# Edge phase of the GNN kernel: VectorE builds one-hot batches a full group ahead, and carry selection moves to a later point in the group

A Trainium2 kernel in raw Bass, reviewed for correctness before it was run.

## The reference

~~~python
import numpy as np
import jax
import jax.numpy as jnp
def _softmax(x, axis=-1):
    return jax.nn.softmax(x, axis=axis)
def _gelu(x):
    return jax.nn.gelu(x, approximate=True)
def _silu(x):
    return jax.nn.silu(x)
def _sigmoid(x):
    return jax.nn.sigmoid(x)
def _layernorm(x, axis=-1, eps=1e-05):
    m = jnp.mean(x, axis=axis, keepdims=True)
    v = jnp.var(x, axis=axis, keepdims=True)
    return (x - m) / jnp.sqrt(v + eps)
def _scatter_add(tgt, idx, src, axis=0):
    return tgt.at[idx].add(src)
def _segment_sum(src, seg, n):
    return jax.ops.segment_sum(src, seg, n)
kernel_name = 'mk_gnn_resnorm_d1_gnn_r8_697fc6'
def setup_inputs(seed: int=0):
    np.random.seed(seed)
    _w = jnp.asarray
    def _rec_inputs():
        import jax
        import jax.numpy as jnp
        _gk = jax.random.key(seed)
        x = -0.0003713 + 1 * jax.random.normal(jax.random.fold_in(_gk, 1), (6250, 256), jnp.float32)
        src = jax.random.randint(jax.random.fold_in(_gk, 2), (100000,), 0, 6250, jnp.int32)
        dst = jax.random.randint(jax.random.fold_in(_gk, 3), (100000,), 0, 6250, jnp.int32)
        _o = jnp.argsort(dst, stable=True)
        src = src[_o]
        dst = dst[_o]
        return (x, src, dst)
    x, src, dst = _rec_inputs()
    def _L0_gnn_setup():
        import jax, jax.numpy as jnp
        import numpy as np
        import math
        N_NODES = 6250
        N_EDGES = 200000
        C = 256
        H = 8
        HD = C // H
        def _layernorm(x, g, b, eps=1e-05):
            mu = jnp.mean(x, axis=-1, keepdims=True)
            var = jnp.mean(jnp.square(x - mu), axis=-1, keepdims=True)
            return (x - mu) * jax.lax.rsqrt(var + eps) * g + b
        key = jax.random.key(seed)
        ks = jax.random.split(key, 16)
        s = 0.02
        d = {'feat': jax.random.normal(ks[0], (N_NODES, C), jnp.float32), 'edge_src': jax.random.randint(ks[1], (N_EDGES,), 0, N_NODES), 'edge_dst': jax.random.randint(ks[2], (N_EDGES,), 0, N_NODES), 'Wq': jax.random.normal(ks[3], (C, C), jnp.float32) * s, 'bq': jnp.zeros((C,), jnp.float32), 'Wk': jax.random.normal(ks[4], (C, C), jnp.float32) * s, 'bk': jnp.zeros((C,), jnp.float32), 'Wv': jax.random.normal(ks[5], (C, C), jnp.float32) * s, 'bv': jnp.zeros((C,), jnp.float32), 'Wp': jax.random.normal(ks[6], (C, C), jnp.float32) * s, 'bp': jnp.zeros((C,), jnp.float32), 'ln_g': jnp.ones((C,), jnp.float32), 'ln_b': jnp.zeros((C,), jnp.float32), 'W1': jax.random.normal(ks[7], (4 * C, C), jnp.float32) * s, 'b1': jnp.zeros((4 * C,), jnp.float32), 'W2': jax.random.normal(ks[8], (C, 4 * C), jnp.float32) * s, 'b2': jnp.zeros((C,), jnp.float32)}
        return d
    _L0_gnn_all = _L0_gnn_setup()
    _L0_gnn_in = {k: v for k, v in _L0_gnn_all.items() if k in ('Wq', 'bq', 'Wk', 'bk', 'Wv', 'bv', 'Wp', 'bp', 'ln_g', 'ln_b', 'W1', 'b1', 'W2', 'b2')}
    del _L0_gnn_all
    return {'x': x, 'src': src, 'dst': dst, 'L0_gnn_Wq': _L0_gnn_in['Wq'], 'L0_gnn_bq': _L0_gnn_in['bq'], 'L0_gnn_Wk': _L0_gnn_in['Wk'], 'L0_gnn_bk': _L0_gnn_in['bk'], 'L0_gnn_Wv': _L0_gnn_in['Wv'], 'L0_gnn_bv': _L0_gnn_in['bv'], 'L0_gnn_Wp': _L0_gnn_in['Wp'], 'L0_gnn_bp': _L0_gnn_in['bp'], 'L0_gnn_ln_g': _L0_gnn_in['ln_g'], 'L0_gnn_ln_b': _L0_gnn_in['ln_b'], 'L0_gnn_W1': _L0_gnn_in['W1'], 'L0_gnn_b1': _L0_gnn_in['b1'], 'L0_gnn_W2': _L0_gnn_in['W2'], 'L0_gnn_b2': _L0_gnn_in['b2']}
def reference(x, src, dst, L0_gnn_Wq, L0_gnn_bq, L0_gnn_Wk, L0_gnn_bk, L0_gnn_Wv, L0_gnn_bv, L0_gnn_Wp, L0_gnn_bp, L0_gnn_ln_g, L0_gnn_ln_b, L0_gnn_W1, L0_gnn_b1, L0_gnn_W2, L0_gnn_b2):
    import jax
    import jax.numpy as jnp
    def _L0_gnn_ref(feat, edge_src, edge_dst, Wq, bq, Wk, bk, Wv, bv, Wp, bp, ln_g, ln_b, W1, b1, W2, b2):
        import jax, jax.numpy as jnp
        import numpy as np
        import math
        N_NODES = 6250
        N_EDGES = 200000
        C = 256
        H = 8
        HD = C // H
        def _layernorm(x, g, b, eps=1e-05):
            mu = jnp.mean(x, axis=-1, keepdims=True)
            var = jnp.mean(jnp.square(x - mu), axis=-1, keepdims=True)
            return (x - mu) * jax.lax.rsqrt(var + eps) * g + b
        n = feat.shape[0]
        q = (feat @ Wq.T + bq).reshape(n, H, HD)
        k = (feat @ Wk.T + bk).reshape(n, H, HD)
        v = (feat @ Wv.T + bv).reshape(n, H, HD)
        score = jnp.einsum('ehd,ehd->eh', q[edge_dst], k[edge_src])
        score = jnp.clip(score / math.sqrt(HD), -10.0, 10.0)
        smax = jax.ops.segment_max(score, edge_dst, num_segments=n)
        smax = jnp.where(jnp.isfinite(smax), smax, 0.0)
        ex = jnp.exp(score - smax[edge_dst])
        den = jax.ops.segment_sum(ex, edge_dst, num_segments=n)
        alpha = ex / den[edge_dst]
        wv = jax.ops.segment_sum(alpha[:, :, None] * v[edge_src], edge_dst, num_segments=n).reshape(n, C)
        y = wv @ Wp.T + bp
        x = feat + y
        h = _layernorm(x, ln_g, ln_b)
        h = jax.nn.gelu(h @ W1.T + b1, approximate=False) @ W2.T + b2
        return x + h
    x = _layernorm(x + _L0_gnn_ref(x, src, dst, L0_gnn_Wq, L0_gnn_bq, L0_gnn_Wk, L0_gnn_bk, L0_gnn_Wv, L0_gnn_bv, L0_gnn_Wp, L0_gnn_bp, L0_gnn_ln_g, L0_gnn_ln_b, L0_gnn_W1, L0_gnn_b1, L0_gnn_W2, L0_gnn_b2), axis=-1)
    return x
_drawn_inputs = setup_inputs
def setup_inputs(seed=0):
    import zlib
    import numpy as np
    out = dict(_drawn_inputs(seed))
    spreads = {'L0_gnn_bq': (0.0, 0.8),
     'L0_gnn_bk': (0.0, 0.8),
     'L0_gnn_bv': (0.0, 0.504),
     'L0_gnn_bp': (0.0, 0.1),
     'L0_gnn_ln_g': (1.0, 0.6),
     'L0_gnn_ln_b': (0.0, 0.8),
     'L0_gnn_b1': (0.0, 0.485),
     'L0_gnn_b2': (0.0, 0.1)}
    factors = {'L0_gnn_Wq': 8.0, 'L0_gnn_Wk': 8.0, 'L0_gnn_Wv': 4.196, 'L0_gnn_Wp': 2.694}
    for name, (base, spread) in spreads.items():
        noise = np.random.default_rng([zlib.crc32(name.encode()), seed]).standard_normal(out[name].shape)
        drawn = base * np.exp(spread * noise) if base else spread * noise
        out[name] = jnp.asarray(drawn.astype(out[name].dtype))
    for name, factor in factors.items():
        out[name] = (out[name] * factor).astype(out[name].dtype)
    return out
~~~

## The kernel before

This version passed the check below.

~~~python
import concourse.bass as bass
from concourse import mybir
from contextlib import ExitStack
P = 128
NODES, EDGES, C, H = 6250, 100000, 256, 8
HD = C // H
HIDDEN = 4 * C
TILES_PER_BATCH = 4
BATCHES_PER_GROUP = 3
TPG = TILES_PER_BATCH * BATCHES_PER_GROUP
EDGE_TILES = -(-EDGES // P)
GROUPS = -(-EDGE_TILES // TPG)
GROUPS += GROUPS % 2
BATCHES = GROUPS * BATCHES_PER_GROUP
SLOTS = 2 * BATCHES_PER_GROUP
TURNS = GROUPS // 2
ACC = C + H
TB = 125
NODE_TILES = NODES // TB
SB_TILES = 2
SB = TB * SB_TILES
SUPERBLOCKS = NODE_TILES // SB_TILES
KC = C // P
FC = HIDDEN // P
CLIP = 10.0
SCALE = float(HD) ** -0.5
EPS = 1e-5
NEWTON = 4
ROOT_STEPS = 4 + 3 * NEWTON
ROOT_MAGIC = float(0x5F3759DF)
NO_NODE = 1 << 20
def gnn_program(nc, xT, x, w_qkvT, b_qkv, wpT, bp, ln_gb, w1T, b1, w2T, b2, edge_src, edge_dst, bases, out):
    f32, bf16, i32 = mybir.dt.float32, mybir.dt.bfloat16, mybir.dt.int32
    ALU, ACT, AX = mybir.AluOpType, mybir.ActivationFunctionType, mybir.AxisListType
    kv_dram = nc.dram_tensor("kv_rows", [NODES, 2 * C], f32).ap()
    q_dram = nc.dram_tensor("q_parts", [NODES + P, 3 * C], bf16).ap()
    agg_dram = nc.dram_tensor("agg_rows", [NODES + P, ACC], f32).ap()
    ctx = ExitStack()
    with ctx:
        def sb(name, shape, dt=f32):
            return ctx.enter_context(nc.sbuf_tensor(name, shape, dt))
        def sem(name):
            return ctx.enter_context(nc.semaphore(name))
        iota_row = sb("iota_row", [P, P])
        iota_col = sb("iota_col", [P, 1])
        ident = sb("ident", [P, P])
        zeros16 = sb("zeros16", [P, 3 * C], bf16)
        wqkv_sb = sb("wqkv_sb", [P, KC, 3 * C])
        bqkv_sb = sb("bqkv_sb", [P, 3 * C])
        wp_sb = sb("wp_sb", [P, KC, C])
        w1_sb = sb("w1_sb", [P, KC, HIDDEN])
        w2_sb = sb("w2_sb", [P, FC, C])
        bp_sb = sb("bp_sb", [P, C])
        b2_sb = sb("b2_sb", [P, C])
        lngb_sb = sb("lngb_sb", [P, KC, 2])
        b1_sb = sb("b1_sb", [P, FC])
        bases_sb = sb("bases_sb", [1, GROUPS], i32)
        xT_sb = sb("xT_sb", [P, 2, KC, TB])
        q_full = sb("q_full", [P, 2, C])
        q_rest = sb("q_rest", [P, 2, 2, C])
        q_out = sb("q_out", [P, 2, 3 * C], bf16)
        kv_out = sb("kv_out", [P, 2, 2 * C])
        src_sb = sb("src_sb", [P, 2, TPG], i32)
        dst_sb = sb("dst_sb", [P, 2, TPG + 2], i32)
        dloc = sb("dloc", [P, 2, TPG + 2])
        qwin = sb("qwin", [P, 2, 3 * C], bf16)
        kv = sb("kv", [P, SLOTS, TILES_PER_BATCH, 2 * C])
        onehot = sb("onehot", [P, SLOTS, TILES_PER_BATCH, P])
        onehotT = sb("onehotT", [P, 2, TILES_PER_BATCH * P], bf16)
        prod = sb("prod", [P, 2, TILES_PER_BATCH * C])
        score = sb("score", [P, 2, TILES_PER_BATCH * H])
        clipped = sb("clipped", [P, 2, TILES_PER_BATCH * H])
        ev = sb("ev", [P, BATCHES_PER_GROUP, TILES_PER_BATCH, ACC])
        carry_sel = sb("carry_sel", [P, 2, P])
        acc_sb = sb("acc_sb", [P, 2, ACC])
        agg_in = sb("agg_in", [P, 2, SB_TILES, ACC])
        x_in = sb("x_in", [P, 2, SB_TILES, C])
        den = sb("den", [P, 2, SB_TILES, H])
        rden = sb("rden", [P, 2, SB_TILES, H])
        wv = sb("wv", [P, SB_TILES, C])
        wvT = sb("wvT", [P, SB_TILES, KC, TB])
        x_bp = sb("x_bp", [P, 2, SB_TILES, C])
        x_b2 = sb("x_b2", [P, 2, SB_TILES, C])
        x2 = sb("x2", [P, 2, SB_TILES, C])
        xx = sb("xx", [P, 2, SB_TILES, C])
        hn = sb("hn", [P, SB_TILES, C])
        stats = sb("stats", [P, SB_TILES, 6])
        mv = sb("mv", [P, SB_TILES, 2])
        rstd = sb("rstd", [P, SB_TILES, 5])
        hT = sb("hT", [P, KC, SB])
        hidT = sb("hidT", [P, FC, SB])
        z = sb("z", [P, SB_TILES, C])
        zstats = sb("zstats", [P, SB_TILES, 6])
        zmv = sb("zmv", [P, SB_TILES, 2])
        zrstd = sb("zrstd", [P, SB_TILES, 5])
        y_out = sb("y_out", [P, 2, SB_TILES, C])
        bank = [ctx.enter_context(nc.psum_tensor(f"bank{i}", [P, 512], f32)) for i in range(4)]
        quad = ctx.enter_context(nc.psum_tensor("quad", [P, 4, 512], f32))
        s_w = sem("weights_in")
        s_w3 = sem("weights3_in")
        s_id = sem("ident_steps")
        s_const = sem("constants_ready")
        s_zero = sem("tails_zeroed")
        s_x = [sem(f"xT_in{t}") for t in range(2)]
        s_mm = sem("qkv_done")
        s_qfull = sem("q_biased")
        s_qhi = sem("q_hi_done")
        s_qr1 = sem("q_rest1_done")
        s_qmid = sem("q_mid_done")
        s_qr2 = sem("q_rest2_done")
        s_qlo = sem("q_lo_done")
        s_kvb = sem("kv_biased")
        s_qst = [sem(f"q_stored{t}") for t in range(2)]
        s_kvst = [sem(f"kv_stored{t}") for t in range(2)]
        s_src = [sem(f"src_in{t}") for t in range(2)]
        s_dst = [sem(f"dst_in{t}") for t in range(2)]
        s_qwin = [sem(f"qwin_in{t}") for t in range(2)]
        s_kv = [sem(f"kv_in{t}") for t in range(SLOTS)]
        s_dloc = sem("dloc_ready")
        s_csel = sem("carry_sel_ready")
        s_oh = sem("onehot_ready")
        s_ohT = sem("onehot_transposed")
        s_ohTc = sem("onehotT_copied")
        s_qe = sem("q_rows_ready")
        s_prod = sem("prod_ready")
        s_score = sem("score_ready")
        s_clip = sem("clipped_ready")
        s_exp = sem("exp_ready")
        s_ev = sem("weighted_ready")
        s_acc = sem("batch_summed")
        s_grp = sem("group_summed")
        s_accc = sem("sums_copied")
        s_aggst = sem("sums_stored")
        s3_in = [sem(f"node_rows_in{t}") for t in range(2)]
        s3_den = sem("den_guarded")
        s3_rden = sem("den_inverted")
        s3_wv = sem("wv_ready")
        s3_wvT = sem("wv_transposed")
        s3_wvTc = sem("wvT_copied")
        s3_xbp = sem("x_bp_ready")
        s3_xb2 = sem("x_b2_ready")
        s3_y = sem("y_ready")
        s3_x2 = sem("x2_ready")
        s3_xx = sem("xx_ready")
        s3_st = sem("stats_ready")
        s3_mv = sem("mv_ready")
        s3_rs = sem("rstd_ready")
        s3_hn = sem("hn_ready")
        s3_hTp = sem("h_transposed")
        s3_hT = sem("hT_copied")
        s3_f1 = sem("ffn1_done")
        s3_gelu = sem("gelu_done")
        s3_f2 = sem("ffn2_done")
        s3_z = sem("z_ready")
        s3_zst = sem("zstats_ready")
        s3_zmv = sem("zmv_ready")
        s3_zrs = sem("zrstd_ready")
        s3_out = sem("y_out_ready")
        s3_st_out = [sem(f"out_stored{t}") for t in range(2)]
        block = ctx.enter_context(nc.Block())
        s_gate_pool = sem("gate_pool")
        s_gate_dve = sem("gate_dve")
        def turns(eng, body, count):
            body(0)
            with eng.Fori(1, count - 1) as turn:
                body(turn)
            body(count - 1)
        def exists(n, count):
            return 0 <= n < count if isinstance(n, int) else True
        @block.sync
        def _(sp):
            sp.dma_start(wqkv_sb[:], w_qkvT.rearrange("(k p) n -> p k n", p=P)).then_inc(s_w, 16)
            sp.dma_start(bqkv_sb[:], b_qkv.broadcast_to([P, 3 * C])).then_inc(s_w, 16)
            def load_x(t, turn):
                if exists(turn - 1, NODE_TILES // 2):
                    sp.wait_ge(s_mm, 2 * turn + t - 1)
                sp.dma_start(xT_sb[:, t], xT[:, bass.ds((2 * turn + t) * TB, TB)]
                             .rearrange("(k p) n -> p k n", p=P)).then_inc(s_x[t], 16)
            def store_rows(t, turn):
                row = (2 * turn + t) * TB
                sp.wait_ge(s_qlo, 2 * turn + t + 1)
                sp.dma_start(q_dram[bass.ds(row, TB), :], q_out[0:TB, t]).then_inc(s_qst[t], 16)
                sp.wait_ge(s_kvb, 2 * turn + t + 1)
                sp.dma_start(kv_dram[bass.ds(row, TB), :], kv_out[0:TB, t]).then_inc(s_kvst[t], 16)
            n1 = NODE_TILES // 2
            load_x(0, 0)
            load_x(1, 0)
            sp.dma_start(wp_sb[:], wpT.rearrange("(k p) n -> p k n", p=P)).then_inc(s_w3, 16)
            sp.dma_start(w1_sb[:], w1T.rearrange("(k p) n -> p k n", p=P)).then_inc(s_w3, 16)
            sp.dma_start(w2_sb[:], w2T.rearrange("(k p) n -> p k n", p=P)).then_inc(s_w3, 16)
            sp.dma_start(bp_sb[:], bp.broadcast_to([P, C])).then_inc(s_w3, 16)
            sp.dma_start(b2_sb[:], b2.broadcast_to([P, C])).then_inc(s_w3, 16)
            sp.dma_start(lngb_sb[:], ln_gb).then_inc(s_w3, 16)
            sp.dma_start(b1_sb[:], b1).then_inc(s_w3, 16)
            with sp.Fori(1, n1) as turn:
                for t in range(2):
                    load_x(t, turn)
                for t in range(2):
                    store_rows(t, turn - 1)
            for t in range(2):
                store_rows(t, n1 - 1)
            sp.wait_ge(s_const, 1)
            sp.dma_start(q_dram[NODES:NODES + P, :], zeros16[:]).then_inc(s_zero, 16)
            sp.dma_start(bases_sb[:], bases).then_inc(s_zero, 16)
            sp.wait_ge(s_zero, 32)
            for t in range(2):
                sp.wait_ge(s_qst[t], 16 * n1)
            def load_group(g, t, turn):
                if exists(turn - 1, TURNS):
                    for b in range(BATCHES_PER_GROUP):
                        sp.wait_ge(s_kv[t * BATCHES_PER_GROUP + b], 64 * turn)
                sp.dma_start(src_sb[:, t], edge_src[bass.ds(g, 1), :, :].rearrange("g p n -> (g p) n"))\
                    .then_inc(s_src[t], 16)
                if exists(turn - 1, TURNS):
                    sp.wait_ge(s_dloc, g - 1)
                sp.dma_start(dst_sb[:, t], edge_dst[bass.ds(g, 1), :, :].rearrange("g p n -> (g p) n"))\
                    .then_inc(s_dst[t], 16)
                base = sp.value_load(bases_sb[0:1, bass.ds(g, 1)], min_val=0, max_val=NODES - 1)
                if exists(turn - 1, TURNS):
                    sp.wait_ge(s_qe, BATCHES_PER_GROUP * (g - 1))
                sp.dma_start(qwin[:, t], q_dram[bass.ds(base, P), :]).then_inc(s_qwin[t], 16)
            load_group(0, 0, 0)
            load_group(1, 1, 0)
            with sp.Fori(1, TURNS) as turn:
                for t in range(2):
                    load_group(2 * turn + t, t, turn)
            sp.wait_ge(s_aggst, 16 * GROUPS)
            def load_nodes(t, turn):
                s = 2 * turn + t
                if exists(turn - 1, 1 << 20):
                    sp.wait_ge(s3_wv, s - 1)
                    sp.wait_ge(s3_xb2, s - 1)
                rows = bass.ds(s * SB, SB)
                sp.dma_start(agg_in[0:TB, t], agg_dram[rows, :].rearrange("(a p) n -> p a n", p=TB))\
                    .then_inc(s3_in[t], 16)
                sp.dma_start(x_in[0:TB, t], x[rows, :].rearrange("(a p) n -> p a n", p=TB))\
                    .then_inc(s3_in[t], 16)
            def store_nodes(t, turn):
                s = 2 * turn + t
                sp.wait_ge(s3_out, s + 1)
                sp.dma_start(out[bass.ds(s * SB, SB), :].rearrange("(a p) n -> p a n", p=TB),
                             y_out[0:TB, t]).then_inc(s3_st_out[t], 16)
            load_nodes(0, 0)
            load_nodes(1, 0)
            n3 = SUPERBLOCKS // 2
            with sp.Fori(1, n3) as turn:
                for t in range(2):
                    load_nodes(t, turn)
                    store_nodes(t, turn - 1)
            load_nodes(0, n3)
            store_nodes(0, n3 - 1)
            store_nodes(1, n3 - 1)
            store_nodes(0, n3)
            sp.wait_ge(s3_st_out[0], 16 * (n3 + 1))
            sp.wait_ge(s3_st_out[1], 16 * n3)
        @block.gpsimd
        def _(pool):
            nc.gpsimd.memset(zeros16[:], 0.0).then_inc(s_const, 1)
            nc.gpsimd.iota(iota_row[:], [[1, P]], base=0, channel_multiplier=0,
                           allow_small_or_imprecise_dtypes=True).then_inc(s_const, 1)
            nc.gpsimd.iota(iota_col[:], [[0, 1]], base=0, channel_multiplier=1,
                           allow_small_or_imprecise_dtypes=True).then_inc(s_const, 1)
            nc.gpsimd.memset(ident[:], 0.0).then_inc(s_id, 1)
            nc.gpsimd.memset(carry_sel[:], 0.0).then_inc(s_const, 1)
            nc.gpsimd.memset(acc_sb[:], 0.0).then_inc(s_const, 1)
            pool.wait_ge(s_id, 1)
            nc.gpsimd.affine_select(out=ident[:], in_=ident[:], compare_op=ALU.not_equal, fill=1.0,
                                    base=0, pattern=[[-1, P]], channel_multiplier=1).then_inc(s_const, 1)
            def rest(t, turn):
                n = 2 * turn + t
                pool.wait_ge(s_qhi, n + 1)
                nc.gpsimd.tensor_tensor(q_rest[0:TB, t, 0], q_full[0:TB, t], q_out[0:TB, t, 0:C],
                                        ALU.subtract).then_inc(s_qr1, 1)
                pool.wait_ge(s_qmid, n + 1)
                nc.gpsimd.tensor_tensor(q_rest[0:TB, t, 1], q_rest[0:TB, t, 0], q_out[0:TB, t, C:2 * C],
                                        ALU.subtract).then_inc(s_qr2, 1)
            with pool.Fori(0, NODE_TILES // 2) as turn:
                for t in range(2):
                    rest(t, turn)
            for t in range(2):
                pool.wait_ge(s_kvst[t], 16 * (NODE_TILES // 2))
            def gather(turn):
                for slot in range(SLOTS):
                    t, b = divmod(slot, BATCHES_PER_GROUP)
                    if b == 0:
                        pool.wait_ge(s_src[t], 16 * (turn + 1))
                    if exists(turn - 1, TURNS):
                        pool.wait_ge(s_ev, SLOTS * turn + slot - SLOTS + 1)
                    pool.sem_inc(s_gate_pool, 1)
                    for i in range(TILES_PER_BATCH):
                        col = b * TILES_PER_BATCH + i
                        nc.gpsimd.indirect_dma_start(
                            out=kv[:, slot, i, :], out_offset=None, in_=kv_dram,
                            in_offset=bass.IndirectOffsetOnAxis(ap=src_sb[:, t, col:col + 1], axis=0),
                        ).then_inc(s_kv[slot], 16)
            turns(pool, gather, TURNS)
            def sums(t, turn):
                s = 2 * turn + t
                pool.wait_ge(s3_in[t], 32 * (turn + 1))
                if exists(turn - 1, 1 << 20):
                    pool.wait_ge(s3_x2, s - 1)
                for a in range(SB_TILES):
                    last = nc.gpsimd.tensor_tensor(x_bp[0:TB, t, a], x_in[0:TB, t, a], bp_sb[0:TB], ALU.add)
                last.then_inc(s3_xbp, 1)
                if exists(turn - 1, 1 << 20):
                    pool.wait_ge(s3_xx, s - 1)
                for a in range(SB_TILES):
                    last = nc.gpsimd.tensor_tensor(x_b2[0:TB, t, a], x_in[0:TB, t, a], b2_sb[0:TB], ALU.add)
                last.then_inc(s3_xb2, 1)
                pool.wait_ge(s3_x2, s + 1)
                pool.wait_ge(s3_xb2, s + 1)
                if exists(turn - 1, 1 << 20):
                    pool.wait_ge(s3_z, s - 1)
                nc.gpsimd.tensor_tensor(xx[0:TB, t], x2[0:TB, t], x_b2[0:TB, t], ALU.add).then_inc(s3_xx, 1)
            pool.wait_ge(s_w3, 16 * 7)
            for t in range(2):
                sums(t, 0)
            with pool.Fori(1, SUPERBLOCKS // 2) as turn:
                for t in range(2):
                    sums(t, turn)
            sums(0, SUPERBLOCKS // 2)
        @block.tensor
        def _(pe):
            def project(t, turn):
                n = 2 * turn + t
                pe.wait_ge(s_x[t], 16 * (turn + 1))
                if exists(turn - 1, NODE_TILES // 2):
                    pe.wait_ge(s_kvb, n - 1)
                for k in range(KC):
                    nc.tensor.matmul(bank[2 + t][0:TB, 0:C], xT_sb[:, t, k], wqkv_sb[:, k, 0:C],
                                     start=(k == 0), stop=(k == KC - 1))
                for k in range(KC):
                    last = nc.tensor.matmul(quad[0:TB, t, :], xT_sb[:, t, k], wqkv_sb[:, k, C:3 * C],
                                            start=(k == 0), stop=(k == KC - 1))
                last.then_inc(s_mm, 1)
            pe.wait_ge(s_w, 32)
            for t in range(2):
                project(t, 0)
            with pe.Fori(1, NODE_TILES // 2) as turn:
                for t in range(2):
                    project(t, turn)
            def transposes(n, slot, turn):
                pe.wait_ge(s_oh, n + 1)
                if exists(n - 2, BATCHES):
                    pe.wait_ge(s_ohTc, n - 1)
                for i in range(TILES_PER_BATCH):
                    last = nc.tensor.transpose(bank[slot % 2][:, i * P:(i + 1) * P],
                                               onehot[:, slot, i], ident[:])
                last.then_inc(s_ohT, 1)
            def q_rows(n, slot, turn):
                t, b = divmod(slot, BATCHES_PER_GROUP)
                if b == 0:
                    pe.wait_ge(s_qwin[t], 16 * (turn + 1))
                pe.wait_ge(s_ohTc, n + 1)
                if exists(n - 2, BATCHES):
                    pe.wait_ge(s_prod, n - 1)
                for i in range(TILES_PER_BATCH):
                    rows = quad[:, 2 * (slot % 2) + i // 2, (i % 2) * C:(i % 2 + 1) * C]
                    for part in range(3):
                        last = nc.tensor.matmul(rows, onehotT[:, slot % 2, i * P:(i + 1) * P],
                                                qwin[:, t, part * C:(part + 1) * C],
                                                start=(part == 0), stop=(part == 2))
                last.then_inc(s_qe, 1)
            def sums(n, slot, g):
                t, b = divmod(slot, BATCHES_PER_GROUP)
                pe.wait_ge(s_ev, n + 1)
                if b == 0 and exists(g - 2, GROUPS):
                    pe.wait_ge(s_accc, g - 1)
                for i in range(TILES_PER_BATCH):
                    last = nc.tensor.matmul(bank[2 + t][:, 0:ACC], onehot[:, slot, i], ev[:, b, i],
                                            start=(b == 0 and i == 0), stop=False)
                last.then_inc(s_acc, 1)
                if b == BATCHES_PER_GROUP - 1:
                    if exists(g - 1, GROUPS):
                        pe.wait_ge(s_accc, g)
                    pe.wait_ge(s_csel, g + 1)
                    nc.tensor.matmul(bank[2 + t][:, 0:ACC], carry_sel[:, t], acc_sb[:, 1 - t],
                                     start=False, stop=True).then_inc(s_grp, 1)
            def edges(turn):
                for slot in range(SLOTS):
                    n = SLOTS * turn + slot
                    if exists(n + 1, BATCHES):
                        transposes(n + 1, (slot + 1) % SLOTS, turn)
                    q_rows(n, slot, turn)
                    if exists(n - 2, BATCHES):
                        behind = 2 * turn + (slot - 2) // BATCHES_PER_GROUP
                        sums(n - 2, (slot - 2) % SLOTS, behind)
            pe.wait_ge(s_const, 6)
            pe.wait_ge(s_kvb, NODE_TILES)
            transposes(0, 0, 0)
            turns(pe, edges, TURNS)
            for n in (BATCHES - 2, BATCHES - 1):
                sums(n, n % SLOTS, n // BATCHES_PER_GROUP)
            pe.wait_ge(s_accc, GROUPS)
            pe.wait_ge(s_w3, 16 * 7)
            def transpose_wv(s, t):
                pe.wait_ge(s3_wv, s + 1)
                if exists(s - 1, SUPERBLOCKS):
                    pe.wait_ge(s3_wvTc, s)
                for a in range(SB_TILES):
                    for k in range(KC):
                        last = nc.tensor.transpose(bank[0][:, (a * KC + k) * TB:(a * KC + k + 1) * TB],
                                                   wv[0:TB, a, k * P:(k + 1) * P], ident[0:TB, 0:TB])
                last.then_inc(s3_wvT, 1)
            def project_out(s, t):
                pe.wait_ge(s3_wvTc, s + 1)
                if exists(s - 1, SUPERBLOCKS):
                    pe.wait_ge(s3_x2, s)
                for a in range(SB_TILES):
                    for k in range(KC):
                        last = nc.tensor.matmul(bank[1][0:TB, a * C:(a + 1) * C], wvT[:, a, k],
                                                wp_sb[:, k], start=(k == 0), stop=(k == KC - 1))
                last.then_inc(s3_y, 1)
            def transpose_h(s, t):
                pe.wait_ge(s3_hn, s + 1)
                if exists(s - 1, SUPERBLOCKS):
                    pe.wait_ge(s3_hT, s)
                for k in range(KC):
                    for a in range(SB_TILES):
                        last = nc.tensor.transpose(bank[2][:, k * SB + a * TB:k * SB + (a + 1) * TB],
                                                   hn[0:TB, a, k * P:(k + 1) * P], ident[0:TB, 0:TB])
                last.then_inc(s3_hTp, 1)
            def ffn1(s, t):
                pe.wait_ge(s3_hT, s + 1)
                for pair in range(FC // 2):
                    if pair >= 2 or exists(s - 1, SUPERBLOCKS):
                        pe.wait_ge(s3_gelu, (FC // 2) * s + pair - 1)
                    for j in range(2):
                        f = 2 * pair + j
                        for k in range(KC):
                            last = nc.tensor.matmul(quad[:, pair % 2, j * SB:(j + 1) * SB],
                                                    w1_sb[:, k, f * P:(f + 1) * P], hT[:, k],
                                                    start=(k == 0), stop=(k == KC - 1))
                    last.then_inc(s3_f1, 1)
            def ffn2(s, t, a):
                pe.wait_ge(s3_gelu, (FC // 2) * (s + 1))
                if a == 0 and exists(s - 2, SUPERBLOCKS):
                    pe.wait_ge(s3_z, s - 1)
                for f in range(FC):
                    last = nc.tensor.matmul(quad[0:TB, 2 + t, a * C:(a + 1) * C],
                                            hidT[:, f, a * TB:(a + 1) * TB], w2_sb[:, f],
                                            start=(f == 0), stop=(f == FC - 1))
                last.then_inc(s3_f2, 1)
            def superblock(s, t):
                ffn1(s, t)
                more = exists(s + 1, SUPERBLOCKS)
                if more:
                    transpose_wv(s + 1, 1 - t)
                ffn2(s, t, 0)
                if more:
                    project_out(s + 1, 1 - t)
                ffn2(s, t, 1)
                if more:
                    transpose_h(s + 1, 1 - t)
            transpose_wv(0, 0)
            project_out(0, 0)
            transpose_h(0, 0)
            superblock(0, 0)
            superblock(1, 1)
            with pe.Fori(1, SUPERBLOCKS // 2) as turn:
                for t in range(2):
                    superblock(2 * turn + t, t)
            superblock(SUPERBLOCKS - 1, 0)
        @block.scalar
        def _(act):
            def parts(t, turn):
                n = 2 * turn + t
                act.wait_ge(s_qfull, n + 1)
                if exists(turn - 1, NODE_TILES // 2):
                    act.wait_ge(s_qst[t], 16 * turn)
                    act.wait_ge(s_qr2, n - 1)
                nc.scalar.activation(q_out[0:TB, t, 0:C], q_full[0:TB, t], ACT.Copy).then_inc(s_qhi, 1)
                act.wait_ge(s_qr1, n + 1)
                nc.scalar.activation(q_out[0:TB, t, C:2 * C], q_rest[0:TB, t, 0], ACT.Copy).then_inc(s_qmid, 1)
                act.wait_ge(s_qr2, n + 1)
                nc.scalar.activation(q_out[0:TB, t, 2 * C:3 * C], q_rest[0:TB, t, 1], ACT.Copy)\
                    .then_inc(s_qlo, 1)
            for t in range(2):
                parts(t, 0)
            with act.Fori(1, NODE_TILES // 2) as turn:
                for t in range(2):
                    parts(t, turn)
            def copy_onehotT(n, slot):
                act.wait_ge(s_ohT, n + 1)
                if exists(n - 2, BATCHES):
                    act.wait_ge(s_qe, n - 1)
                nc.scalar.activation(onehotT[:, slot % 2], bank[slot % 2][:], ACT.Copy).then_inc(s_ohTc, 1)
            def exponent(n, slot):
                act.wait_ge(s_clip, n + 1)
                if exists(n - 3, BATCHES):
                    act.wait_ge(s_acc, n - 2)
                nc.scalar.activation(ev[:, slot % BATCHES_PER_GROUP, :, C:ACC],
                                     clipped[:, slot % 2].rearrange("p (i h) -> p i h", h=H),
                                     ACT.Exp, scale=SCALE).then_inc(s_exp, 1)
            def finish_group(g, t):
                act.wait_ge(s_grp, g + 1)
                if exists(g - 2, GROUPS):
                    act.wait_ge(s_aggst, 16 * (g - 1))
                nc.scalar.activation(acc_sb[:, t], bank[2 + t][:, 0:ACC], ACT.Copy).then_inc(s_accc, 1)
                base = act.value_load(bases_sb[0:1, bass.ds(g, 1)], min_val=0, max_val=NODES - 1)
                act.wait_ge(s_accc, g + 1)
                if exists(g - 1, GROUPS):
                    act.wait_ge(s_aggst, 16 * g)
                act.dma_start(agg_dram[bass.ds(base, P), :], acc_sb[:, t]).then_inc(s_aggst, 16)
            def edges(turn):
                for slot in range(SLOTS):
                    n = SLOTS * turn + slot
                    t, b = divmod(slot, BATCHES_PER_GROUP)
                    if exists(n + 1, BATCHES):
                        copy_onehotT(n + 1, (slot + 1) % SLOTS)
                    exponent(n, slot)
                    g = 2 * turn + t - 1
                    if b == BATCHES_PER_GROUP - 1 and exists(g, GROUPS):
                        finish_group(g, 1 - t)
            act.wait_ge(s_const, 6)
            act.wait_ge(s_zero, 32)
            copy_onehotT(0, 0)
            turns(act, edges, TURNS)
            finish_group(GROUPS - 1, (GROUPS - 1) % 2)
            act.wait_ge(s_w3, 16 * 7)
            def copy_wvT(s, t):
                act.wait_ge(s3_wvT, s + 1)
                if exists(s - 1, SUPERBLOCKS):
                    act.wait_ge(s3_y, s)
                nc.scalar.activation(wvT[:].rearrange("p a k n -> p (a k n)"),
                                     bank[0][:, 0:SB_TILES * C * TB // P], ACT.Copy).then_inc(s3_wvTc, 1)
            def copy_hT(s, t):
                act.wait_ge(s3_hTp, s + 1)
                if exists(s - 1, SUPERBLOCKS):
                    act.wait_ge(s3_f1, (FC // 2) * s)
                for k in range(KC):
                    last = nc.scalar.activation(hT[:, k], bank[2][:, k * SB:(k + 1) * SB], ACT.Identity,
                                                scale=lngb_sb[:, k, 0:1], bias=lngb_sb[:, k, 1:2])
                last.then_inc(s3_hT, 1)
            def gelu(s, t):
                for pair in range(FC // 2):
                    act.wait_ge(s3_f1, (FC // 2) * s + pair + 1)
                    if pair == 0 and exists(s - 1, SUPERBLOCKS):
                        act.wait_ge(s3_f2, 2 * s)
                    for j in range(2):
                        f = 2 * pair + j
                        last = nc.scalar.activation(hidT[:, f], quad[:, pair % 2, j * SB:(j + 1) * SB],
                                                    ACT.Gelu, bias=b1_sb[:, f:f + 1])
                    last.then_inc(s3_gelu, 1)
            def superblock(s, t):
                gelu(s, t)
                if exists(s + 1, SUPERBLOCKS):
                    copy_wvT(s + 1, 1 - t)
                    copy_hT(s + 1, 1 - t)
            copy_wvT(0, 0)
            copy_hT(0, 0)
            superblock(0, 0)
            superblock(1, 1)
            with act.Fori(1, SUPERBLOCKS // 2) as turn:
                for t in range(2):
                    superblock(2 * turn + t, t)
            superblock(SUPERBLOCKS - 1, 0)
        @block.vector
        def _(dve):
            def biases(t, turn):
                n = 2 * turn + t
                dve.wait_ge(s_mm, n + 1)
                if exists(turn - 1, NODE_TILES // 2):
                    dve.wait_ge(s_qr1, n - 1)
                nc.vector.tensor_tensor(q_full[0:TB, t], bank[2 + t][0:TB, 0:C], bqkv_sb[0:TB, 0:C],
                                        ALU.add).then_inc(s_qfull, 1)
                if exists(turn - 1, NODE_TILES // 2):
                    dve.wait_ge(s_kvst[t], 16 * turn)
                nc.vector.tensor_tensor(kv_out[0:TB, t], quad[0:TB, t, :], bqkv_sb[0:TB, C:3 * C],
                                        ALU.add).then_inc(s_kvb, 1)
            dve.wait_ge(s_w, 32)
            for t in range(2):
                biases(t, 0)
            with dve.Fori(1, NODE_TILES // 2) as turn:
                for t in range(2):
                    biases(t, turn)
            def locate(g, t, turn):
                dve.wait_ge(s_dst[t], 16 * (turn + 1))
                if exists(g - 2, GROUPS):
                    dve.wait_ge(s_oh, BATCHES_PER_GROUP * (g - 1))
                    dve.wait_ge(s_csel, g - 1)
                nc.vector.tensor_tensor(dloc[:, t], dst_sb[:, t],
                                        dst_sb[:, t, TPG:TPG + 1].broadcast_to([P, TPG + 2]),
                                        ALU.subtract).then_inc(s_dloc, 1)
            def select_carry(g, t):
                if exists(g - 2, GROUPS):
                    dve.wait_ge(s_grp, g - 1)
                dve.wait_ge(s_dloc, g + 1)
                nc.vector.tensor_scalar(carry_sel[:, t, 0:1], iota_col[:], dloc[:, t, TPG + 1:TPG + 2], 0.0,
                                        ALU.add, ALU.is_equal).then_inc(s_csel, 1)
            def onehots(n, slot, g, turn):
                t, b = divmod(slot, BATCHES_PER_GROUP)
                if b == 0:
                    locate(g, t, turn)
                    select_carry(g, t)
                if exists(n - SLOTS, BATCHES):
                    dve.wait_ge(s_acc, n - SLOTS + 1)
                cols = dloc[:, t, b * TILES_PER_BATCH:(b + 1) * TILES_PER_BATCH]
                nc.vector.tensor_tensor(onehot[:, slot],
                                        iota_row[:].unsqueeze(1).broadcast_to([P, TILES_PER_BATCH, P]),
                                        cols.unsqueeze(2).broadcast_to([P, TILES_PER_BATCH, P]),
                                        ALU.is_equal).then_inc(s_oh, 1)
            def products(n, slot, turn):
                dve.wait_ge(s_kv[slot], 64 * (turn + 1))
                dve.wait_ge(s_qe, n + 1)
                if exists(n - 2, BATCHES):
                    dve.wait_ge(s_score, n - 1)
                h = slot % 2
                nc.vector.tensor_tensor(prod[:, h].rearrange("p (i c) -> p i c", c=C), kv[:, slot, :, 0:C],
                                        quad[:, 2 * h:2 * h + 2, :].rearrange("p a (b c) -> p (a b) c", c=C),
                                        ALU.mult).then_inc(s_prod, 1)
            def scores(n, slot):
                dve.wait_ge(s_prod, n + 1)
                if exists(n - 2, BATCHES):
                    dve.wait_ge(s_clip, n - 1)
                nc.vector.tensor_reduce(score[:, slot % 2], prod[:, slot % 2].rearrange("p (h d) -> p h d", d=HD),
                                        AX.X, ALU.add).then_inc(s_score, 1)
            def clip(n, slot):
                dve.wait_ge(s_score, n + 1)
                if exists(n - 2, BATCHES):
                    dve.wait_ge(s_exp, n - 1)
                nc.vector.tensor_scalar(clipped[:, slot % 2], score[:, slot % 2], CLIP / SCALE, -CLIP / SCALE,
                                        ALU.min, ALU.max).then_inc(s_clip, 1)
            def weight(n, slot, turn):
                dve.wait_ge(s_exp, n + 1)
                b = slot % BATCHES_PER_GROUP
                shape = [P, TILES_PER_BATCH, H, HD]
                nc.vector.tensor_tensor(ev[:, b, :, 0:C].rearrange("p i (h d) -> p i h d", d=HD),
                                        kv[:, slot, :, C:2 * C].rearrange("p i (h d) -> p i h d", d=HD),
                                        ev[:, b, :, C:ACC].unsqueeze(3).broadcast_to(shape),
                                        ALU.mult).then_inc(s_ev, 1)
            def edges(turn):
                for slot in range(SLOTS):
                    n = SLOTS * turn + slot
                    products(n, slot, turn)
                    if exists(n - 1, BATCHES):
                        weight(n - 1, (slot - 1) % SLOTS, turn)
                    scores(n, slot)
                    if exists(n + 2, BATCHES):
                        ahead = (slot + 2) % SLOTS
                        onehots(n + 2, ahead, 2 * turn + (slot + 2) // BATCHES_PER_GROUP,
                                turn + (slot + 2) // SLOTS)
                    clip(n, slot)
            dve.wait_ge(s_const, 6)
            onehots(0, 0, 0, 0)
            onehots(1, 1, 0, 0)
            turns(dve, edges, TURNS)
            weight(BATCHES - 1, SLOTS - 1, TURNS - 1)
            def normalise(s, t, turn):
                dve.wait_ge(s3_in[t], 32 * (turn + 1))
                if exists(s - 2, SUPERBLOCKS):
                    dve.wait_ge(s3_rden, s - 1)
                nc.vector.tensor_scalar(den[0:TB, t], agg_in[0:TB, t, :, C:ACC], 1e-30, None, ALU.max)\
                    .then_inc(s3_den, 1)
                dve.wait_ge(s3_den, s + 1)
                if exists(s - 1, SUPERBLOCKS):
                    dve.wait_ge(s3_wv, s)
                nc.vector.reciprocal(rden[0:TB, t], den[0:TB, t]).then_inc(s3_rden, 1)
                dve.wait_ge(s3_rden, s + 1)
                if exists(s - 1, SUPERBLOCKS):
                    dve.wait_ge(s3_wvT, s)
                nc.vector.tensor_tensor(wv[0:TB].rearrange("p a (h d) -> p a h d", d=HD),
                                        agg_in[0:TB, t, :, 0:C].rearrange("p a (h d) -> p a h d", d=HD),
                                        rden[0:TB, t].unsqueeze(3).broadcast_to([TB, SB_TILES, H, HD]),
                                        ALU.mult).then_inc(s3_wv, 1)
            def residual(s, t):
                dve.wait_ge(s3_y, s + 1)
                dve.wait_ge(s3_xbp, s + 1)
                if exists(s - 2, SUPERBLOCKS):
                    dve.wait_ge(s3_xx, s - 1)
                nc.vector.tensor_tensor(x2[0:TB, t], bank[1][0:TB, 0:SB_TILES * C]
                                        .rearrange("p (a c) -> p a c", c=C), x_bp[0:TB, t],
                                        ALU.add).then_inc(s3_x2, 1)
            def inverse_root(s, var, r, s_rs):
                v, half, shifted, y, y2 = (r[0:TB, :, c:c + 1] for c in (1, 2, 3, 0, 4))
                steps = [0]
                def step(instruction):
                    instruction.then_inc(s_rs, 1)
                    steps[0] += 1
                    dve.wait_ge(s_rs, ROOT_STEPS * s + steps[0])
                step(nc.vector.tensor_scalar(v, var, EPS, None, ALU.add))
                nc.vector.tensor_scalar(half, v, -0.5, None, ALU.mult).then_inc(s_rs, 1)
                steps[0] += 1
                step(nc.vector.tensor_scalar(shifted.bitcast(i32), v.bitcast(i32), 1, None,
                                             ALU.logical_shift_right))
                step(nc.vector.tensor_scalar(y.bitcast(i32), shifted.bitcast(i32), -1.0, ROOT_MAGIC,
                                             ALU.mult, ALU.add))
                for _ in range(NEWTON):
                    step(nc.vector.tensor_tensor(y2, y, y, ALU.mult))
                    step(nc.vector.tensor_tensor(y2, y2, half, ALU.mult))
                    step(nc.vector.scalar_tensor_tensor(y, y2, 1.5, y, ALU.add, ALU.mult))
                assert steps[0] == ROOT_STEPS
            def layer_norm(s, src, dst, st, mvt, rs, s_in, s_st, s_mv, s_rs, s_out):
                dve.wait_ge(s_in, s + 1)
                if exists(s - 1, SUPERBLOCKS):
                    dve.wait_ge(s_mv, s)
                    dve.wait_ge(s_out, s)
                for a in range(SB_TILES):
                    last = nc.vector.bn_stats(st[0:TB, a], src[0:TB, a])
                last.then_inc(s_st, 1)
                dve.wait_ge(s_st, s + 1)
                dve.sem_inc(s_gate_dve, 1)
                for a in range(SB_TILES):
                    last = nc.vector.bn_aggr(mvt[0:TB, a], st[0:TB, a])
                last.then_inc(s_mv, 1)
                dve.wait_ge(s_mv, s + 1)
                inverse_root(s, mvt[0:TB, :, 1:2], rs, s_rs)
                for a in range(SB_TILES):
                    last = nc.vector.tensor_scalar(dst[0:TB, a], src[0:TB, a], mvt[0:TB, a, 0:1], rs[0:TB, a, 0:1],
                                                   ALU.subtract, ALU.mult)
                last.then_inc(s_out, 1)
            def front_norm(s, t):
                if exists(s - 1, SUPERBLOCKS):
                    dve.wait_ge(s3_hTp, s)
                layer_norm(s, x2[:, t], hn, stats, mv, rstd, s3_x2, s3_st, s3_mv, s3_rs, s3_hn)
            def finish(s, t, turn):
                dve.wait_ge(s3_f2, 2 * (s + 1))
                dve.wait_ge(s3_xx, s + 1)
                if exists(s - 1, SUPERBLOCKS):
                    dve.wait_ge(s3_out, s)
                nc.vector.tensor_tensor(z[0:TB], quad[0:TB, 2 + t, :].rearrange("p (a c) -> p a c", c=C),
                                        xx[0:TB, t], ALU.add).then_inc(s3_z, 1)
                if exists(s - 2, SUPERBLOCKS):
                    dve.wait_ge(s3_st_out[t], 16 * turn)
                layer_norm(s, z, y_out[:, t], zstats, zmv, zrstd, s3_z, s3_zst, s3_zmv, s3_zrs, s3_out)
            def superblock(s, t, turn):
                if exists(s + 1, SUPERBLOCKS):
                    normalise(s + 1, 1 - t, turn + t)
                    residual(s + 1, 1 - t)
                    front_norm(s + 1, 1 - t)
                finish(s, t, turn)
            normalise(0, 0, 0)
            residual(0, 0)
            front_norm(0, 0)
            superblock(0, 0, 0)
            superblock(1, 1, 0)
            with dve.Fori(1, SUPERBLOCKS // 2) as turn:
                for t in range(2):
                    superblock(2 * turn + t, t, turn)
            superblock(SUPERBLOCKS - 1, 0, SUPERBLOCKS // 2)
def kernel(**inputs):
    import numpy as np
    import concourse.bacc as bacc
    from concourse.bass_utils import run_bass_kernel_spmd
    p = "L0_gnn_"
    a = {k: np.asarray(v) for k, v in inputs.items()}
    x = a["x"]
    fill = GROUPS * TPG * P - EDGES
    src = np.concatenate([a["src"], np.zeros(fill, a["src"].dtype)])
    dst = np.concatenate([a["dst"], np.full(fill, NO_NODE, a["dst"].dtype)])
    def by_group(e):
        return np.ascontiguousarray(e.reshape(GROUPS, TPG, P).transpose(0, 2, 1))
    first = np.minimum(np.arange(GROUPS) * TPG * P, (EDGES - 1) // (TPG * P) * TPG * P)
    bases = np.concatenate([np.zeros(1, dst.dtype), dst[first[1:]]])
    before = np.concatenate([np.full(1, -NO_NODE, dst.dtype), bases[:-1]])
    columns = np.stack([bases, before], axis=1)
    edge_dst = np.concatenate([by_group(dst), np.broadcast_to(columns[:, None, :], (GROUPS, P, 2))], axis=2)
    arrays = {
        "xT": x.T, "x": x,
        "w_qkvT": np.concatenate([a[p + "Wq"], a[p + "Wk"], a[p + "Wv"]], axis=0).T,
        "b_qkv": np.concatenate([a[p + "bq"], a[p + "bk"], a[p + "bv"]])[None],
        "wpT": a[p + "Wp"].T, "bp": a[p + "bp"][None],
        "ln_gb": np.stack([a[p + "ln_g"], a[p + "ln_b"]], axis=1).reshape(KC, P, 2).transpose(1, 0, 2),
        "w1T": a[p + "W1"].T, "b1": a[p + "b1"].reshape(FC, P).T,
        "w2T": a[p + "W2"].T, "b2": a[p + "b2"][None],
        "edge_src": by_group(src), "edge_dst": edge_dst, "bases": bases[None],
    }
    nc = bacc.Bacc("TRN2", target_bir_lowering=False, num_devices=1)
    args = []
    arrays = {k: np.ascontiguousarray(v) for k, v in arrays.items()}
    for name, v in arrays.items():
        args.append(nc.dram_tensor(name, v.shape, mybir.dt.from_np(v.dtype), kind="ExternalInput").ap())
    args.append(nc.dram_tensor("out", (NODES, C), mybir.dt.float32, kind="ExternalOutput").ap())
    gnn_program(nc, *args)
    r = run_bass_kernel_spmd(nc, [arrays], core_ids=[0])
    return r.results[0]["out"]
~~~

## The change

The change deepens the lookahead of the VectorE edge loop from two batches to `AHEAD = BATCHES_PER_GROUP`, so the one-hot matrices of a whole group are ready before the TensorE needs them. Carry selection leaves the one-hot path, where it had to wait for the group two back to be summed. It now runs after the second batch of its own group, shortly before its matmul uses it. The arithmetic is unchanged; only the order of VectorE work moves, to take a stall off the critical path.

~~~diff
--- before.py
+++ after.py
@@ -13,8 +13,9 @@
 GROUPS += GROUPS % 2
 BATCHES = GROUPS * BATCHES_PER_GROUP
 SLOTS = 2 * BATCHES_PER_GROUP
 TURNS = GROUPS // 2
+AHEAD = BATCHES_PER_GROUP
 ACC = C + H
 TB = 125
 NODE_TILES = NODES // TB
 SB_TILES = 2
@@ -591,9 +592,9 @@
             def onehots(n, slot, g, turn):
                 t, b = divmod(slot, BATCHES_PER_GROUP)
                 if b == 0:
                     locate(g, t, turn)
-                    select_carry(g, t)
+                    dve.wait_ge(s_dloc, g + 1)
                 if exists(n - SLOTS, BATCHES):
                     dve.wait_ge(s_acc, n - SLOTS + 1)
                 cols = dloc[:, t, b * TILES_PER_BATCH:(b + 1) * TILES_PER_BATCH]
                 nc.vector.tensor_tensor(onehot[:, slot],
@@ -635,16 +636,19 @@
                     products(n, slot, turn)
                     if exists(n - 1, BATCHES):
                         weight(n - 1, (slot - 1) % SLOTS, turn)
                     scores(n, slot)
-                    if exists(n + 2, BATCHES):
-                        ahead = (slot + 2) % SLOTS
-                        onehots(n + 2, ahead, 2 * turn + (slot + 2) // BATCHES_PER_GROUP,
-                                turn + (slot + 2) // SLOTS)
+                    if exists(n + AHEAD, BATCHES):
+                        onehots(n + AHEAD, (slot + AHEAD) % SLOTS,
+                                2 * turn + (slot + AHEAD) // BATCHES_PER_GROUP,
+                                turn + (slot + AHEAD) // SLOTS)
                     clip(n, slot)
+                    t, b = divmod(slot, BATCHES_PER_GROUP)
+                    if b == 1:
+                        select_carry(2 * turn + t, t)
             dve.wait_ge(s_const, 6)
-            onehots(0, 0, 0, 0)
-            onehots(1, 1, 0, 0)
+            for n in range(AHEAD):
+                onehots(n, n, 0, 0)
             turns(dve, edges, TURNS)
             weight(BATCHES - 1, SLOTS - 1, TURNS - 1)
             def normalise(s, t, turn):
                 dve.wait_ge(s3_in[t], 32 * (turn + 1))
~~~

## The check

The check is the build for the chip, then a run in the instruction-level simulator with its race detector on. The run must end, and the outputs must be finite and agree with the reference within bounds. The ways it can end:

A. it passes
B. a data race: two accesses to the same memory (SBUF, PSUM or DRAM) that nothing orders, a PSUM bank conflict among them
C. a semaphore race: a wait that different increments can meet, or an increment or clear that is not ordered with a wait and can change what the wait sees
D. deadlock or hang: instructions wait on each other for ever, whether the build finds the cycle, the simulator stops, or the run times out
E. NaN or inf turns up in an output or on the way
F. wrong values: finite, but they differ from the reference by more than the check allows
G. a read of memory that was never written or still holds another tile's data, or an access out of bounds
H. the build refuses the kernel: no space, an operand or instruction that the hardware rules do not allow, or a check of the builder such as low-precision accumulation
I. the chip stops the program with an error

## The review, before the run

The constants are GROUPS = 66, BATCHES = 198, SLOTS = 6, TURNS = 33 and AHEAD = 3. "Iteration n" below means the pass of an engine's `edges` that handles batch n. At iteration n VectorE runs `products(n)`, `weight(n-1)`, `scores(n)`, `onehots(n+3)` and `clip(n)`. When n = 3g+1 it then runs `select_carry(g)`.

**`dloc`, two halves (least trust).**
- `locate(g)` now runs at iteration 3g-3 and overwrites the half of group g-2.
- One set of readers is the one-hots of g-2, the last being batch 3g-4. They are covered by `dve.wait_ge(s_oh, BATCHES_PER_GROUP * (g - 1))`; by then 3g one-hots have been issued, so the wait can be met.
- The other reader is `select_carry(g-2)`, now at iteration 3g-5. It is covered by `dve.wait_ge(s_csel, g - 1)`. That increment is issued two iterations before the wait, so VectorE does not block on its own later work.
- The first case checks: `locate(2)` at n=3 needs `s_csel >= 1`, and `select_carry(0)` ran at n=1.
- The Trainium skill's VectorE page says program order alone does not make a same-engine read-after-write safe. The wait formerly inside `select_carry` is restored as `dve.wait_ge(s_dloc, g + 1)` before the first one-hot. `select_carry` also keeps its own copy.

**`carry_sel`.**
- The write for g waits `s_grp >= g-1`, so the carry matmul of g-2 has finished reading. That matmul is in TensorE iteration 3g-2. `products(3g+1)` has already waited for `q_rows(3g+1)`, so the matmul was issued long before.
- The reader at TensorE iteration 3g+4 waits `s_csel, g + 1`. The producer is at VectorE iteration 3g+1, which leaves slack.
- The last groups, 64 and 65, are selected in `body(32)`. `s_csel` ends at 66, which the tail `sums(197)` requires.

**`onehot`, six slots.**
- `onehots(n+3)` reuses the slot of batch n-3 and waits `s_acc >= n-2`.
- `sums(n-3)` sits in TensorE iteration n-1, ahead of `q_rows(n)`. VectorE has already seen `q_rows(n)` through `dve.wait_ge(s_qe, n + 1)`, so this wait cannot close a cycle.
- The earlier transpose of the same slot precedes `sums` on TensorE.

**SP feed for the earlier `locate`.**
- The load of `dst(g)` needs the gathers of batches 3g-6 to 3g-4, `s_dloc >= g-1`, and the preceding `qwin` load with `s_qe >= 3g-6`. All of these come before VectorE iteration 3g-3.
- The gather of 3g-4 needs `s_ev >= 3g-9`, which is long satisfied.
- `dst(g+2)` is issued only after `locate(g)`, so two loads on one `s_dst[t]` are not in flight together. This keeps the DMA page's rule on shared completion semaphores.

**TensorE and ScalarE cycles.**
- `transposes(n+1)` needs `s_oh >= n+2`, now supplied at iteration n-2.
- `weight(n-1)` needs `exponent(n-1)`, which needs `clip(n-1)` and `sums(n-4)`. The carry selection that TensorE may meet first is at VectorE iteration n-5.
- `finish_group(g)` at ScalarE iteration 3g+5 needs the carry matmul at TensorE iteration 3g+4. No cycle appears.

**Trip boundaries.**
- The prologue builds batches 0 to 2. Iterations 0 to 194 build 3 to 197. `exists(n + AHEAD, BATCHES)` stops the last turn after its slots 0 to 2.
- In the symbolic loop (turns 1 to 31) the largest batch built is 194 and the largest group is 64, with turn index 32, matching SP's last load.
- `select_carry` in the loop has g >= 2, so its unconditional `s_grp` wait is right. Groups 0 and 1 use integers and skip it.

**Other safe points.**
- No shape, dtype, operand placement or PSUM access changes.
- At most two waits now precede the moved instructions, where `products` already has three.
- `prod`, `score`, `clipped`, `ev`, `kv` and `acc_sb` keep their own explicit waits; none relied on the removed early `s_grp` wait.
- Values are identical to the passing version.

Chances: A 93%, B 2%, C 1%, D 2%, E 0%, F 1%, G 0%, H 1%, I 0%.

Forecast: A

## The result

The version passed the check.

## An earlier try

An earlier version of this change failed with a data race:

~~~text
RaceCondition: Single-core race (core 0)
READ(dloc) without proper synchronization with prior op WRITE(dloc) which is DVE instruction #101, but this READ is only synchronized with DVE instructions through #100.
Prior Instruction I-2076 : DVE TensorTensor wait:S[dst_in0]>=16 out=[dt.float32@dloc_set:[[28, 128], [1, 14]]] in=[dt.int32@dst_sb_set:[[28, 128], [1, 14]], dt.int32@dst_sb_set+12:[[28, 128], [0, 14]]] op=AluOpType.subtract  update:S[dloc_ready]++1
Current Instruction I-2077 : DVE TensorTensor out=[dt.float32@onehot_set:[[3072, 128], [1, 512]]] in=[dt.float32@iota_row_set:[[128, 128], [0, 4], [1, 128]], dt.float32@dloc_set:[[28, 128], [1, 4], [0, 128]]] op=AluOpType.is_equal  update:S[onehot_ready]++1
~~~

From that version to this one:

~~~diff
--- before.py
+++ after.py
@@ -593,6 +593,7 @@
                 t, b = divmod(slot, BATCHES_PER_GROUP)
                 if b == 0:
                     locate(g, t, turn)
+                    dve.wait_ge(s_dloc, g + 1)
                 if exists(n - SLOTS, BATCHES):
                     dve.wait_ge(s_acc, n - SLOTS + 1)
                 cols = dloc[:, t, b * TILES_PER_BATCH:(b + 1) * TILES_PER_BATCH]
~~~

## Which parts matter

Each of these was run through the same check:

- the change without its part at lines 595 to 595 (from `select_carry(g, t)`) of the kernel before: passed the check
- the change without its part at lines 639 to 646 (from `if exists(n + 2, BATCHES):`) of the kernel before: deadlocked ("DeadlockException: Deadlock detected! / simulate(): machine quiescent with 10 timeline(s) still parked — deadlock: /   core 0 I-1661: parked on SemWait { wait: SyncWait { sync_type: semaphore, id: 139, ant_name: Some("clipped_ready"), wait_mode: sem_ge_imm, wait_value: Some(5), wait_reg: None }, receive_overhead_ns: 4 }")

## Why

The place that decided between the two versions is `dloc`. `locate` writes it and increments `s_dloc`. The one-hot that follows on the same engine reads it through `cols = dloc[:, t, ...]`. In the kernel before, the wait between them sat inside `select_carry`, called right after `locate`: `dve.wait_ge(s_dloc, g + 1)`. Moving `select_carry` away takes that wait with it.

The earlier try left nothing in its place, and the race detector stopped it: "READ(dloc) without proper synchronization with prior op WRITE(dloc) which is DVE instruction #101". The 50 node tiles issue two VectorE instructions each, so #101 is the first `locate`, in the prologue. The reader is the one-hot of batch 0. The final version adds one wait after `locate(g, t, turn)`. Batches two and three of a group need no further wait, since VectorE has already seen `s_dloc` at g+1.

The first run with a part left out agrees. It keeps `select_carry(g, t)` at the old place, so the `s_dloc` wait inside it still stands before the one-hots, and it passed. In that run the carry selection happens twice per group and `s_csel` reaches 132 instead of 66. By reading, the carry matmul stays ordered all the same. `sums(3g+2)` waits `s_ev` at 3g+3, given by `weight(3g+2)` in VectorE iteration 3g+3, after the second selection at 3g+1. That run also shows that the early selection does not deadlock with three batches of lookahead. By reading, the move is not needed for correctness; the early selection alone, without the second one, was not run.

The second run reverts the lookahead, the prologue and the new `select_carry` call together, while the old call stays removed. No code then increments `s_csel`. With the old depth of two, VectorE reaches `onehots(6)` in iteration 4, after `scores(4)` and before `clip(4)`. Its `locate(2)` waits `dve.wait_ge(s_csel, g - 1)`, that is 1, and never gets it. Four clips have been issued, so `exponent(4)` on ScalarE parks on "clipped_ready" with wait value 5, as printed. The tool text names only that waiter; the VectorE one follows from the code. The run shows that `s_csel` must keep a producer. It does not test the depth of two by itself.

In the final version the producer precedes the wait: `select_carry(g-2)` runs in iteration 3g-5 and `locate(g)` in 3g-3. The same wait protects the last column of `dloc` from being overwritten while the selection still reads it. With `AHEAD` at six, `locate(g)` would come at 3g-6, before the selection it waits for, and VectorE would block on its own later instruction (not run).

Two other reuses hold by their lines. From group 2 on, `carry_sel` is rewritten only after `dve.wait_ge(s_grp, g - 1)`. A one-hot slot is rewritten only after `dve.wait_ge(s_acc, n - SLOTS + 1)`, given in TensorE iteration n'-1 when VectorE is in iteration n' = n-3.

The evidence does not settle whether the change saves time, since no timing is printed. A version with the depth of two and only the selection moved was not run.

## On a chip

The Trainium skill's page on the Vector engine reports that a same-engine read-after-write without a semaphore can be read stale on silicon (measured there for a per-partition scalar operand and for the tail of a tile), so the restored `s_dloc` wait matters there as well. The pass does not show how fast the edge loop runs on a chip; nothing shown measures it.

## The review in hindsight

The forecast of A was right. The deciding step was to notice that `select_carry` had carried the `s_dloc` wait for the one-hots, and that the change puts it back: "The wait formerly inside `select_carry` is restored as `dve.wait_ge(s_dloc, g + 1)` before the first one-hot." The earlier try, which lacks that line and has no other wait in its place, failed. The count of `s_csel` against iterations 3g-5 and 3g-3 also holds, and the second left-out run shows what happens when that semaphore has no producer.

One detail was loose. "At most two waits now precede the moved instructions" undercounts `locate`, which has three: `s_dst`, `s_oh` and `s_csel`. The claim still leads nowhere bad, because `products` also has three. For `carry_sel` the review relied on `s_csel`, which is sound; `sums` also waits `s_ev` from a later VectorE iteration, which orders the same write.

## What to carry to other kernels

When a helper is moved out of a sequence, list the waits inside it and ask which later instructions were relying on them, not just which ones the helper needed itself. On VectorE, a same-engine read-after-write needs a wait or an explicit drain that covers it: the race detector refused the version that had neither between the write and the read. When a call that increments a semaphore moves, check that every wait on that semaphore can still reach its count, and that a same-engine producer it counts on comes earlier in program order; with the producer gone the engines parked, and the waiter the tool printed was on another semaphore than the one that had lost its producer.
